# A change to a kernel

A Trainium2 kernel in raw Bass. Each change is traced through the code before it is run; then its result is given, and at the end why.

## The inputs

From the reference program:

~~~python
kernel_name = 'mk_dlrm_tower_d1_rec_r8_b34b01'
~~~

The reference program's inputs, by name, type and shape:

~~~text
r_dense_t: float32 [2048, 256]
ids: int32 [2048, 26]
tbl_0: float32 [1000, 64]
tbl_1: float32 [1000, 64]
tbl_2: float32 [1000, 64]
tbl_3: float32 [125000, 64]
tbl_4: float32 [12500, 64]
tbl_5: float32 [12500, 64]
tbl_6: float32 [12500, 64]
tbl_7: float32 [1000, 64]
tbl_8: float32 [12500, 64]
tbl_9: float32 [12500, 64]
tbl_10: float32 [1000, 64]
tbl_11: float32 [125000, 64]
tbl_12: float32 [125000, 64]
tbl_13: float32 [12500, 64]
tbl_14: float32 [12500, 64]
tbl_15: float32 [1000, 64]
tbl_16: float32 [1250, 64]
tbl_17: float32 [12500, 64]
tbl_18: float32 [1000, 64]
tbl_19: float32 [1000, 64]
tbl_20: float32 [1250, 64]
tbl_21: float32 [1000, 64]
tbl_22: float32 [1000, 64]
tbl_23: float32 [1250, 64]
tbl_24: float32 [1000, 64]
tbl_25: float32 [1250, 64]
W_top1: float32 [768, 512]
b_top1: float32 [512]
W_top2: float32 [512, 256]
b_top2: float32 [256]
W_top3: float32 [256, 1]
L0_rec_Wd: float32 [128, 256]
L0_rec_gd: float32 [128]
L0_rec_bd: float32 [128]
L0_rec_Ws: float32 [128, 64]
L0_rec_gs: float32 [128]
L0_rec_bs: float32 [128]
L0_rec_Wsi: float32 [32, 26]
L0_rec_gsi: float32 [32]
L0_rec_bsi: float32 [32]
L0_rec_Wl: float32 [512, 528]
L0_rec_gl: float32 [512]
L0_rec_bl: float32 [512]
~~~

## The kernel

This version passes the check below. Parts that the changes do not touch are left out, as marked.

~~~python
from contextlib import ExitStack
import numpy as np
import concourse.bass as bass
from concourse import mybir
F32 = mybir.dt.float32
F32R = mybir.dt.float32r
I32 = mybir.dt.int32
ALU = mybir.AluOpType
ACT = mybir.ActivationFunctionType
AX = mybir.AxisListType.X
EPS = 1e-5
VOCAB = [1000, 1000, 1000, 125000, 12500, 12500, 12500, 1000, 12500, 12500, 1000, 125000, 125000,
         12500, 12500, 1000, 1250, 12500, 1000, 1000, 1250, 1000, 1000, 1250, 1000, 1250]
B = 2048
NF = len(VOCAB)
D = 64
E = 128
NP = 32
DD = 256
ML = 512
USED = 384
H1, H2 = 512, 256
SQ = 4
GU = 8
SU = SQ * GU
UB = 4
SB = UB * SU
GB = UB * GU
NB = B // SB
NT = 13
PAIRS = (4, 3, 3, 3)
FIRST = (0, 4, 7, 10)
GN = 2 * NT
NG = NB * GN
HALF = SB // 2
SPAN = 6
UH = SU // 2
UNDER_WAY = 4
SLOTS = NP + 2
KC = 5
NK = 18
NKA = 11
ZROW = NP * SLOTS
PACK = 384
ZPAD = 3 + NP * (SLOTS + 1)
COL_SUM, COL_ONE, COL_ONES = 31, 63, 96
def pair_at(p, k):
    row, slot = divmod(p * SLOTS + 2 + p + k, SLOTS)
    if row >= NP or slot < 2 or slot - 2 == row:
        return None
    return max(row, slot - 2), min(row, slot - 2)
def interaction_rows():
    at = [pair_at(p, k + 1) for k in range(NK) for p in range(NP)]
    taken, rows = set(), []
    for pair in at:
        if pair is None or pair in taken:
            rows.append((-1, NP + 1, NP + 1))
# ... lines 58 to 63 left out
    assert len(taken) == NP * (NP - 1) // 2 and len(rows) == KC * 128
    return rows
def landings(j, one, batches):
    return 16 * len(range(one, 2 * PAIRS[j], UNDER_WAY)) * batches
def samples_of(t):
    return 128 * t // NF, (128 * t + 127) // NF
def parts_of_u(j):
    lo, hi = UH * j, UH * j + UH - 1
    parts = []
    for t in range(NT):
        first, last = samples_of(t)
        if first <= hi and last >= lo:
            parts.append((t, max(first, lo), min(last, hi)))
    assert parts[-1][0] < FIRST[j] + PAIRS[j]
    return parts
def dlrm_kernel(nc, a):
    scratch = nc.dram_tensor("products", (NB, 128, GB, SLOTS), F32, kind="Internal").ap()
    with ExitStack() as ctx:
        def sb(name, shape, dt=F32):
            return ctx.enter_context(nc.sbuf_tensor(name, shape, dt))
        def pb(name):
            return ctx.enter_context(nc.psum_tensor(name, [128, 512], F32))
        def sem(name):
            return ctx.enter_context(nc.semaphore(name))
# ... lines 88 to 133 left out
        index = sb("index", [128, NB, NT, 2], I32)
        rows = sb("rows", [128, UB, GU, D])
        et = sb("et", [128, GU // 2, 128])
        prod = sb("prod", [128, GU, D])
        var_e = sb("var_e", [128, GU])
        var_g = sb("var_g", [128, GU])
        sd_e = sb("sd_e", [128, GU])
        rs_e = sb("rs_e", [128, GU])
        rows_n = sb("rows_n", [128, NT, 2, D])
        ut_high = sb("ut_high", [128, UH * NP], F32R)
# ... lines 144 to 147 left out
        y_rs = sb("y_rs", [E, SU])
        feat = sb("feat", [E, UB, SU, SLOTS])
        zs = sb("zs", [128, 2, GU, SLOTS])
        dense_x = sb("dense_x", [128, DD])
        dt = sb("dt", [128, 2, 128])
        dt_all = sb("dt_all", [128, NB, 2, 128])
        x_stat = sb("x_stat", [128, 6])
        x_mv = sb("x_mv", [128, 2])
        x_sd = sb("x_sd", [128, 1])
        x_rs = sb("x_rs", [128, 1])
        x_hat = sb("x_hat", [128, E])
        x_g = sb("x_g", [128, E])
        x_full = sb("x_full", [128, E])
        zb = sb("zb", [128, ZPAD])
        zc = sb("zc", [128, KC * 128])
        zt_high = sb("zt_high", [128, KC, 128], F32R)
        zt_low = sb("zt_low", [128, KC, 128], F32R)
        l_stat = sb("l_stat", [128, 6])
        l_mv = sb("l_mv", [128, 2])
        l_sd = sb("l_sd", [128, 1])
        l_rs = sb("l_rs", [128, 1])
        z_hat = sb("z_hat", [128, USED])
        hz = sb("hz", [128, 3, 128])
        h1 = sb("h1", [128, 4, 128])
        h2 = sb("h2", [128, 2, 128])
        y_row = sb("y_row", [1, NB, SB])
        eps_col = sb("eps_col", [128, 1])
        p_t, p_q, p_u, p_z, p_a, p_b = (pb(n) for n in ("p_t", "p_q", "p_u", "p_z", "p_a", "p_b"))
        p_y = ctx.enter_context(nc.psum_tensor("p_y", [128, 1024], F32))
        skew = zb[:, 3:3 + NP * (SLOTS + 1)].rearrange("b (p k) -> b p k", k=SLOTS + 1)
        plain = zb[:, 0:ZROW].rearrange("b (p c) -> b p c", c=SLOTS)
        diagonals = skew.rearrange("b p k -> b k p")
        slot_first = plain.rearrange("b p c -> b c p")
        ids_first_in = sem("ids_first_in")
        ids_in = sem("ids_in")
        eye_in = sem("eye_in")
        base_in = sem("base_in")
        first_in = sem("first_in")
        wsi_in = sem("wsi_in")
        fold_in = sem("fold_in")
        w1z_in = sem("w1z_in")
        wl_in = sem("wl_in")
        x_weights_in = sem("x_weights_in")
        top_weights_in = sem("top_weights_in")
        nought_ready = sem("nought_ready")
        wc_done = sem("wc_done")
        wc_ready = sem("wc_ready")
        wy_done = sem("wy_done")
        wsi_ready = sem("wsi_ready")
        bs_picked = sem("bs_picked")
        c_picked = sem("c_picked")
        bias_chain = sem("bias_chain")
        bias_ready = sem("bias_ready")
        prepared = sem("prepared")
        units_ready = sem("units_ready")
        table_loaded = sem("table_loaded")
        bl_done = sem("bl_done")
        bl_ready = sem("bl_ready")
        fold_ready = sem("fold_ready")
        fold_done = sem("fold_done")
        wk_ready = sem("wk_ready")
        wk_summed = sem("wk_summed")
        wk_high_ready = sem("wk_high_ready")
        top_ready = sem("top_ready")
        gathered = [[sem(f"gathered{j}_{one}") for one in range(UNDER_WAY)] for j in range(UB)]
        index_ready = sem("index_ready")
        et_put = sem("et_put")
# ... lines 215 to 232 left out
        zs_ready = sem("zs_ready")
        z_stored = [sem(f"z_stored{m}") for m in range(2)]
        dense_x_in = sem("dense_x_in")
        dt_put = sem("dt_put")
        dt_ready = sem("dt_ready")
        x_done = sem("x_done")
        x_chain = sem("x_chain")
        x_var_ready = sem("x_var_ready")
        x_sd_ready = sem("x_sd_ready")
        x_ready = sem("x_ready")
        xt_done = sem("xt_done")
        xt_ready = sem("xt_ready")
        zb_in = [sem(f"zb_in{quarter}") for quarter in range(UB)]
        read_begun = sem("read_begun")
        sum_put = sem("sum_put")
        zc_ready = sem("zc_ready")
        zt_done = sem("zt_done")
        zt_ready = sem("zt_ready")
        zt_low_ready = sem("zt_low_ready")
        pack_done = sem("pack_done")
        pack_ready = sem("pack_ready")
        l_done = sem("l_done")
        l_stat_ready = sem("l_stat_ready")
        l_var_ready = sem("l_var_ready")
        l_sd_ready = sem("l_sd_ready")
        l_rs_ready = sem("l_rs_ready")
# ... lines 259 to 271 left out
        def after(eng, semaphore, count):
            if not isinstance(count, int) or count > 0:
                eng.wait_ge(semaphore, count)
        def stages(n):
            return n < NB, 1 <= n <= NB, 2 <= n
        def iterations(eng, body, peel=False):
            body(0, 0)
            body(1, 1)
            with eng.Fori(2, NB - 1 if peel else NB) as i:
                body(i, 2)
            if peel:
                body(NB - 1, NB - 1)
            body(NB, NB)
            body(NB + 1, NB + 1)
        def present(n, j):
            units, layer, _ = stages(n)
            return units, (layer if j < 1 else units), (layer if j < 2 else units)
        FOLD = ((0, 1, 2), (3, 4))
        assert [c for chunks in FOLD for c in chunks] == list(range(KC))
        N_FIRST, N_X, N_TOP = 5, 3, 5
        block = ctx.enter_context(nc.Block())
        @block.sync
        def _(sp):
# ... lines 295 to 298 left out
            sp.dma_start(gs_bs[:], a["gs_bs"]).then_inc(first_in, 16)
            sp.dma_start(row_pick[:], a["row_pick"]).then_inc(first_in, 16)
            sp.dma_start(row_mask[:], a["row_mask"]).then_inc(first_in, 16)
            sp.dma_start(eye[:], a["eye"]).then_inc(eye_in, 16)
            sp.dma_start(wsi[:], a["Wsi_rows"]).then_inc(wsi_in, 16)
            sp.dma_start(span_mask[:], a["span_mask"]).then_inc(wsi_in, 16)
            sp.dma_start(ids[:, 1:], a["ids"][:, 1:]).then_inc(ids_in, 16)
            dense = a["dense"].rearrange("(n b) d -> n b d", b=SB)
            def load_dense(i):
                sp.dma_start(dense_x[:], dense[i]).then_inc(dense_x_in, 16)
            def read_quarter(of, quarter, rows=range(SQ)):
                sp.sem_inc(read_begun, 1)
                for s in rows:
                    at = 32 * s + GU * quarter
                    sp.dma_start(plain[at:at + GU],
                                 scratch[of, 32 * s:32 * s + 32, GU * quarter:GU * quarter + GU, :].rearrange("p g c -> g p c")
                                 ).then_inc(zb_in[quarter], 16)
            def body(i, n):
                units, layer, top = stages(n)
                for j in range(UB):
                    if n == 0 and j == 3:
                        load_top()
                    if j == 2 and n < NB - 1:
                        sp.wait_ge(dt_put, i + 1)
                        load_dense(i + 1)
                    if present(n, j)[2]:
                        of, quarter = (i - 1 if j < 2 else i), (j - 2) % UB
                        if n < NB:
                            sp.wait_ge(zs_ready, UB * i + j - 1)
                            sp.dma_start(scratch[of, :, GU * quarter:GU * quarter + GU, :],
                                         zs[:, j % 2]).then_inc(z_stored[j % 2], 16)
                        if j < 2 and n < NB:
                            sp.wait_ge(z_stored[j % 2], 32 * i)
                            read_quarter(of, quarter)
                        if (n, j) == (NB, 1):
                            sp.wait_ge(z_stored[0], 32 * NB)
                            read_quarter(NB - 1, 2)
                            sp.wait_ge(z_stored[1], 32 * NB)
                            read_quarter(NB - 1, 3, range(2))
                        if j == 3:
                            if layer:
                                sp.wait_ge(zc_ready, 2 * i)
                                sp.sem_inc(read_begun, 1)
                            for m in range(2):
                                sp.wait_ge(z_stored[m], 32 * i + 16)
                                read_quarter(of, m)
            load_dense(0)
            sp.dma_start(wd[:], a["WdT"].rearrange("(c p) e -> p c e", p=128)).then_inc(x_weights_in, 16)
            sp.dma_start(gd_b[:], a["gd_rows"]).then_inc(x_weights_in, 16)
            sp.dma_start(bd_b[:], a["bd_rows"]).then_inc(x_weights_in, 16)
            sp.wait_ge(et_put, 1)
            sp.dma_start(w1z[:], a["W1"][0:USED, :].rearrange("(c p) m -> p c m", p=128)).then_inc(w1z_in, 16)
            sp.dma_start(gl_bl[:], a["gl_bl"]).then_inc(w1z_in, 16)
            sp.dma_start(pair_gb[:], a["pair_gb"]).then_inc(fold_in, 16)
            sp.dma_start(masks[:], a["masks"]).then_inc(fold_in, 16)
            sp.wait_ge(et_put, 2)
            sp.dma_start(wl[:], a["Wl_rows"].rearrange("(c p) m -> p c m", p=128)).then_inc(wl_in, 16)
            def load_top():
                sp.dma_start(b1[:], a["b1"]).then_inc(top_weights_in, 16)
                sp.dma_start(w1[:, 3:5, :], a["W1"][ML:ML + DD, :].rearrange("(c p) m -> p c m", p=128)
                             ).then_inc(top_weights_in, 16)
                sp.dma_start(w2[:], a["W2"].rearrange("(c p) m -> p c m", p=128)).then_inc(top_weights_in, 16)
                sp.dma_start(b2[:], a["b2"]).then_inc(top_weights_in, 16)
                sp.dma_start(w3[:], a["W3"]).then_inc(top_weights_in, 16)
# ... lines 363 to 368 left out
        def _(pool):
            for n in range(NB):
                for j in range(UB):
                    k = UB * n + j
                    if k < 2:
                        pool.wait_ge(index_ready, k + 1)
                    elif k == UB:
                        pool.wait_ge(index_ready, 3)
                    after(pool, rows_ready, k - UB + 1)
                    for g in range(2 * PAIRS[j]):
                        if g == 2:
                            after(pool, q_done, k - 1)
                        if g == 4:
                            after(pool, z_done, k - 3)
                        if g >= UNDER_WAY:
                            pool.wait_ge(gathered[j][g % UNDER_WAY], landings(j, g % UNDER_WAY, n) + 16 * (g // UNDER_WAY))
                        t = FIRST[j] + g // 2
                        pool.indirect_dma_start(
                            out=rows[:, j, g, :], out_offset=None, in_=a["table"],
                            in_offset=bass.IndirectOffsetOnAxis(ap=index[:, n, t, g % 2:g % 2 + 1], axis=0),
                        ).then_inc(gathered[j][g % UNDER_WAY], 16)
        @block.tensor
        def _(pe):
            def y_bank(n, h):
                return p_y[:, 512 * h:512 * h + 512] if n < NB else (p_t, p_q)[h][:]
            def hidden_1(n, m, chunks, out, start=True, stop=True):
                for c in chunks:
                    last = nc.tensor.matmul(out, w1[:, c, 128 * m:128 * m + 128],
                                            hz[:, c, :] if c < 3 else dt_all[:, n - 2, c - 3, :],
                                            start=start and c == chunks[0], stop=stop and c == chunks[-1])
                return last
            h1_banks = (p_t[:, 0:128], p_q[:, 0:128], p_z[:, 0:128], p_u[:, 0:128])
            def hidden_2(m, out):
                for c in range(4):
                    last = nc.tensor.matmul(out, w2[:, c, 128 * m:128 * m + 128], h1[:, c, :], start=c == 0, stop=c == 3)
                return last
            def turn_z_hat(i):
                pe.wait_ge(z_hat_ready, i - 1)
                for c in range(3):
                    last = nc.tensor.transpose(p_b[:, 128 * c:128 * c + 128], z_hat[:, 128 * c:128 * c + 128], eye[:])
                last.then_inc(hz_done, 1)
# ... lines 410 to 439 left out
            def body(i, n):
                units, layer, top = stages(n)
                for j in range(UB):
                    k = UB * i + j
                    now, lag1, lag2 = present(n, j)
                    if now:
                        for one in range(UNDER_WAY):
                            pe.wait_ge(gathered[j][one], landings(j, one, i + 1))
                        after(pe, et_ready, k)
                        for m in range(PAIRS[j]):
# ... lines 450 to 460 left out
                    if lag1:
# ... lines 462 to 464 left out
                        after(pe, ut_low_ready, k - 1)
                        of = (j - 1) % UB
                        parts = parts_of_u(of)
                        nc.tensor.matmul(p_u[:], nought[:, 0:128], nought[:], start=True, stop=False)
                        for at, (t, lo, hi) in enumerate(parts):
                            w = SPAN * t - samples_of(t)[0]
                            last = nc.tensor.matmul(
                                p_u[:, NP * (lo - UH * of):NP * (hi + 1 - UH * of)],
                                rows_n[:, t, :, :].rearrange("r h d -> r (h d)"),
                                wsi_c[:, w + lo:w + hi + 1, :].rearrange("r s p -> r (s p)"),
                                start=False, stop=at == len(parts) - 1)
                        last.then_inc(u_done, 1)
                    if now:
# ... lines 478 to 517 left out
                    if j == 3 and layer:
                        if n == 1:
                            pe.wait_ge(wk_summed, 1)
                        pe.wait_ge(zc_ready, 2 * i if n < NB else 2 * NB + 1)
                        if units:
                            pe.wait_ge(xt_ready, i + 1)
# ... lines 524 to 537 left out
                    if lag2:
                        pe.wait_ge(y_ready, UB * NB + 1 if (n, j) == (NB, 1) else k - 1)
                        pe.wait_ge(xt_ready, i if j < 2 else i + 1)
                        after(pe, zs_ready, k - 2)
                        for g in range(GU):
                            for s in range(SQ):
                                f = feat[:, (j - 2) % UB, GU * s + g, :]
                                last = nc.tensor.matmul(p_z[32 * s:32 * s + 32, SLOTS * g:SLOTS * g + SLOTS],
                                                        f[:, 2:SLOTS], f, start=True, stop=True)
                        last.then_inc(z_done, 1)
                    if n == 0 and j == 1:
# ... lines 549 to 607 left out
                    if j == 2 and n == NB + 1:
                        for c in range(4):
                            pe.wait_ge(h1_part_ready[c], 1)
                            for m, of in enumerate((p_y[:, 0:128], p_a[:, 128:256])):
                                last = nc.tensor.matmul(of, w2[:, c, 128 * m:128 * m + 128], h1[:, c, :],
                                                        start=c == 0, stop=c == 3)
                                if c == 3:
# ... lines 615 to 622 left out
        def _(act):
            def relu_1(m, of, signal=h1_ready):
                nc.scalar.activation(h1[:, m, :], of, ACT.Relu, bias=b1z[:, m:m + 1]).then_inc(signal, 1)
            def relu_2(m, of):
                nc.scalar.activation(h2[:, m, :], of[:, 128 * m:128 * m + 128], ACT.Relu, bias=b2[:, m:m + 1]).then_inc(h2_ready, 1)
            def put_out(i, of):
                nc.scalar.copy(y_row[:, i - 2, :], of[0:1, 256:384]).then_inc(out_ready, 1)
            act.wait_ge(units_ready, 1)
            nc.scalar.activation(x_sd[:], eps_col[:], ACT.Sqrt).then_inc(table_loaded, 1)
            act.wait_ge(table_loaded, 1)
            def body(i, n):
                units, layer, top = stages(n)
                for j in range(UB):
# ... lines 636 to 644 left out
                        after(act, out_done, i - 2)
                        relu_2(0, p_b)
                        relu_2(1, p_b)
                    if j == 0 and top and n < NB:
                        act.wait_ge(l_var_ready, i - 1)
                        nc.scalar.activation(l_sd[:], l_mv[:, 1:2], ACT.Sqrt, bias=eps_col[:]).then_inc(l_sd_ready, 1)
                    if lag1 and n < NB:
                        act.wait_ge(u_done, k)
                        after(act, y_done, k - 1)
                        nc.scalar.copy(ut_high[:], p_u[:]).then_inc(ut_high_ready, 1)
                    if j == 3 and layer:
                        for quarter in range(UB):
                            act.wait_ge(zb_in[quarter], 64 * i)
                        act.wait_ge(sum_put, i)
                        after(act, pack_done, i - 1)
                        upto = NK if n < NB else NKA
                        nc.scalar.copy(zc[:, 0:upto * NP].rearrange("b (k p) -> b k p", p=NP), diagonals[:, 0:upto, :]
                                       ).then_inc(zc_ready, 1)
                        if n < NB:
                            nc.scalar.copy(zc[:, NK * NP:].rearrange("b (k p) -> b k p", p=NP), slot_first[:, 0:2, :]
                                           ).then_inc(zc_ready, 1)
                    if j == 0 and units:
                        act.wait_ge(dt_put, i + 1)
                        after(act, x_done, i)
                        nc.scalar.copy(dt[:].rearrange("d c b -> d (c b)"), p_a[:, 0:DD]).then_inc(dt_ready, 1)
                        nc.scalar.copy(dt_all[:, i].rearrange("d c b -> d (c b)"), p_a[:, 0:DD]).then_inc(dt_ready, 1)
                    if j == 0 and top and n < NB:
                        act.wait_ge(hz_done, i - 1)
                        nc.scalar.copy(hz[:].rearrange("d c b -> d (c b)"), p_b[:, 0:USED]).then_inc(hz_ready, 1)
# ... lines 674 to 694 left out
                    if lag1:
                        act.wait_ge(y_done, k)
                        after(act, y_summed, k - 1)
                        if n < NB:
                            nc.scalar.activation(y_sq[:].rearrange("e b p -> e (b p)"), p_y[:], ACT.Square).then_inc(sq_ready, 1)
                        else:
                            for h, of in enumerate((p_t, p_q)):
                                nc.scalar.activation(y_sq[:, UH * h:UH * h + UH].rearrange("e b p -> e (b p)"), of[:], ACT.Square
                                                     ).then_inc(sq_ready, 1)
                    if j == 0 and n == NB:
                        act.wait_ge(y_summed, UB * NB + 1)
                        nc.scalar.activation(y_sd[:], y_sum[:], ACT.Sqrt, bias=eps_col[:], scale=1.0 / NP).then_inc(y_sd_ready, 1)
                    if lag2:
                        act.wait_ge(z_done, k - 1)
                        after(act, z_stored[j % 2], 16 * (2 * i + (j - 2) // 2))
                        nc.scalar.copy(zs[:, j % 2].rearrange("r g c -> r (g c)"), p_z[:, 0:GU * SLOTS]).then_inc(zs_ready, 1)
                    if lag2 and n == NB:
                        act.wait_ge(zs_ready, k - 1)
                        act.dma_start(scratch[NB - 1, :, GU * (2 + j):GU * (3 + j), :], zs[:, j]).then_inc(z_stored[j], 16)
                    if j == 3 and n == NB - 1:
                        act.wait_ge(u_done, UB * NB)
# ... lines 716 to 725 left out
                    if (n, j) in ((0, 3), (1, 1)):
                        if n == 1:
                            act.wait_ge(wk_summed, 1)
                        for c in range(KC - 1) if n == 0 else (KC - 1,):
                            act.wait_ge(wk_ready, c + 1)
                            nc.scalar.copy(wk_high[:, c, :], wk[:, c, :]).then_inc(wk_high_ready, 1)
                    if j == 1 and n == NB or j == 0 and n == NB + 1:
                        act.wait_ge(l_var_ready, i - 1)
                        nc.scalar.activation(l_sd[:], l_mv[:, 1:2], ACT.Sqrt, bias=eps_col[:]).then_inc(l_sd_ready, 1)
                        act.wait_ge(hz_done, i - 1)
                        nc.scalar.copy(hz[:].rearrange("d c b -> d (c b)"), p_b[:, 0:USED]).then_inc(hz_ready, 1)
                    if j == 1 and n == NB:
                        act.wait_ge(z_stored[1], 32 * NB)
                        for s in range(2, SQ):
                            at = 32 * s + GU * 3
                            act.dma_start(plain[at:at + GU],
                                          scratch[NB - 1, 32 * s:32 * s + 32, GU * 3:GU * UB, :].rearrange("p g c -> g p c")
                                          ).then_inc(zb_in[3], 16)
                    if j == 0 and n == NB + 1:
                        act.wait_ge(out_done, NB - 1)
                        put_out(NB, p_y[0:1, 512:])
                    if j == 2 and n == NB + 1:
                        act.wait_ge(h1_part_done, 1)
                        relu_1(0, p_t[:, 0:128], h1_part_ready[0])
                        act.wait_ge(h1_part_done, 3)
                        relu_1(2, p_z[:, 0:128], h1_part_ready[2])
                    if j == 3 and n == NB + 1:
                        act.wait_ge(h2_part_done, 1)
                        relu_2(0, p_y)
                        act.wait_ge(out_done, NB)
# ... lines 756 to 758 left out
        def _(dve):
# ... lines 760 to 763 left out
            nc.vector.tensor_tensor(index[:, 0, PAIRS[0]:, :], ids[:, 0, PAIRS[0]:, :], row_base[:, PAIRS[0]:, :], ALU.add
                                    ).then_inc(index_ready, 1)
            nc.vector.memset(eps_col[:], EPS).then_inc(prepared, 1)
            nc.vector.memset(gram[:], 0.0).then_inc(prepared, 1)
            nc.vector.memset(nought[:].bitcast(F32), 0.0).then_inc(nought_ready, 1)
            dve.wait_ge(wc_done, 1)
            nc.vector.tensor_copy(wc[:], p_b[:, 0:D]).then_inc(wc_ready, 1)
            nc.vector.tensor_scalar(wc_gs[:], p_b[:, 0:D].unsqueeze(1).to_broadcast([E, 2, D]), gs_bs[:, 0:1], None,
                                    ALU.mult).then_inc(wc_ready, 1)
            nc.vector.tensor_scalar(bs_pick[:], row_pick[:], gs_bs[:, 1:2], None, ALU.mult).then_inc(bs_picked, 1)
            nc.vector.memset(feat[:, :, :, 1], 1.0).then_inc(prepared, 1)
            nc.vector.memset(zb[:], 0.0).then_inc(prepared, 1)
            dve.wait_ge(wy_done, 1)
            nc.vector.tensor_copy(wy_high[:], p_t[:, 0:E]).then_inc(bias_chain, 1)
            for h in range(2):
                nc.vector.tensor_scalar(gram[D * h:D * h + D, D * h:D * h + D], p_q[D * h:D * h + D, 0:D], 1.0 / E,
                                        None, ALU.mult).then_inc(prepared, 1)
            dve.wait_ge(bias_chain, 1)
            nc.vector.tensor_tensor(wy_low[:], p_t[:, 0:E], wy_high[:].bitcast(F32), ALU.subtract).then_inc(prepared, 1)
            dve.wait_ge(wsi_in, 32)
            nc.vector.tensor_reduce(wsi_sum[:], wsi[:], AX, ALU.add).then_inc(prepared, 1)
            dve.wait_ge(prepared, 8)
            nc.vector.scalar_tensor_tensor(out=wsi_m[:], in0=wsi_sum[:].unsqueeze(2).to_broadcast([128, NT, NP]),
                                           scalar=-1.0 / NP, in1=wsi[:], op0=ALU.mult, op1=ALU.add).then_inc(prepared, 1)
            dve.wait_ge(prepared, 9)
            nc.vector.sem_inc(units_ready, 1)
            nc.vector.tensor_tensor(wsi_c[:].rearrange("r (t s) p -> r t s p", s=SPAN),
# ... lines 791 to 815 left out
            def prepare_fold():
                dve.wait_ge(fold_in, 32)
                for n, (u, v) in enumerate(((0, 1), (0, 3), (1, 2), (2, 3))):
                    nc.vector.tensor_tensor(pair_x[:, n, :], pair_gb[:, u, :], pair_gb[:, v, :], ALU.mult).then_inc(prepared, 1)
                dve.wait_ge(prepared, 13)
                for c in range(KC):
                    nc.vector.tensor_scalar(fold[:, c, :], masks[:, 0, c, :], pair_x[:, 1, c:c + 1], None, ALU.mult
                                            ).then_inc(prepared, 1)
                for m in (1, 2):
                    dve.wait_ge(prepared, 13 + KC * m)
                    for c in range(KC):
                        nc.vector.scalar_tensor_tensor(
                            out=fold[:, c, :], in0=masks[:, m, c, :], scalar=pair_x[:, m + 1, c:c + 1],
                            in1=fold[:, c, :], op0=ALU.mult, op1=ALU.add).then_inc(prepared, 1)
                dve.wait_ge(prepared, 28)
                nc.vector.sem_inc(fold_ready, 1)
                nc.vector.memset(skew[:, NP - 1:NP, 17], 1.0).then_inc(prepared, 1)
            def prepare_layers(part):
                if part == 0:
                    dve.wait_ge(bl_done, 1)
                    nc.vector.tensor_copy(bl_w1[:], p_b[:, 0:4]).then_inc(bl_ready, 1)
                    dve.wait_ge(w1z_in, 32)
                    for c in range(3):
                        nc.vector.tensor_scalar(w1[:, c, :], w1z[:, c, :], gl_bl[:, 0, c:c + 1], None, ALU.mult
                                                ).then_inc(prepared, 1)
                elif part == 1:
                    dve.wait_ge(wl_in, 16)
                    for c in range(KC):
                        nc.vector.tensor_scalar(wk[:, c, :], wl[:, c, :], pair_x[:, 0, c:c + 1], None, ALU.mult
                                                ).then_inc(wk_ready, 1)
                elif part == 2:
                    dve.wait_ge(fold_done, 1)
                    dve.wait_ge(wk_ready, KC)
                    nc.vector.tensor_tensor(wk[:, KC - 1, :], wk[:, KC - 1, :], p_b[:], ALU.add).then_inc(wk_summed, 1)
                    lower((0, 1))
                elif part == 3:
                    lower((2, 3))
                    dve.wait_ge(top_weights_in, 16 * N_TOP)
                    dve.wait_ge(bl_ready, 1)
                    nc.vector.tensor_tensor(b1z[:], bl_w1[:], b1[:], ALU.add).then_inc(prepared, 1)
                else:
                    lower((4,))
                    dve.wait_ge(prepared, 38)
                    nc.vector.sem_inc(top_ready, 1)
            def lower(chunks):
                for c in chunks:
                    dve.wait_ge(wk_high_ready, c + 1)
                    nc.vector.tensor_tensor(wk_low[:, c, :], wk[:, c, :], wk_high[:, c, :].bitcast(F32), ALU.subtract
                                            ).then_inc(prepared, 1)
            def relu_1(m, of, signal=h1_ready):
                nc.vector.tensor_scalar(h1[:, m, :], of, b1z[:, m:m + 1], 0.0, ALU.add, ALU.max).then_inc(signal, 1)
            def relu_2(m, of):
                nc.vector.tensor_scalar(h2[:, m, :], of[:, 128 * m:128 * m + 128], b2[:, m:m + 1], 0.0, ALU.add, ALU.max
                                        ).then_inc(h2_ready, 1)
            def normalize_layer(i):
                dve.wait_ge(l_done, i - 1)
                nc.vector.bn_stats(l_stat[:], p_b[:]).then_inc(l_stat_ready, 1)
                dve.wait_ge(top_weights_in, 16 * N_TOP)
                dve.wait_ge(l_stat_ready, i - 1)
                nc.vector.bn_aggr(l_mv[:], l_stat[:]).then_inc(l_var_ready, 1)
                dve.wait_ge(l_sd_ready, i - 1)
                nc.vector.reciprocal(l_rs[:], l_sd[:]).then_inc(l_rs_ready, 1)
                dve.wait_ge(l_rs_ready, i - 1)
                nc.vector.tensor_scalar(z_hat[:], p_b[:, 0:USED], l_mv[:, 0:1], l_rs[:], ALU.subtract, ALU.mult
                                ).then_inc(z_hat_ready, 1)
            def body(i, n):
                units, layer, top = stages(n)
                for j in range(UB):
# ... lines 884 to 914 left out
                        relu_2(0, p_y[:, 512:])
                        relu_2(1, p_y[:, 512:])
                    if j == 2 and n == NB + 1:
                        dve.wait_ge(h1_part_done, 2)
                        relu_1(1, p_q[:, 0:128], h1_part_ready[1])
                        dve.wait_ge(h1_part_done, 4)
                        relu_1(3, p_u[:, 0:128], h1_part_ready[3])
                    if j == 3 and n == NB + 1:
                        dve.wait_ge(h2_part_done, 2)
                        relu_2(1, p_a)
                    if j == 3 and n == NB:
                        for quarter in range(UB):
                            dve.wait_ge(zb_in[quarter], 64 * NB)
                        dve.wait_ge(pack_done, NB - 1)
                        nc.vector.tensor_copy(zc[:, NKA * NP:NK * NP].rearrange("b (k p) -> b k p", p=NP), diagonals[:, NKA:NK, :]
                                              ).then_inc(zc_ready, 1)
                        nc.vector.tensor_copy(zc[:, NK * NP:].rearrange("b (k p) -> b k p", p=NP), slot_first[:, 0:2, :]
                                              ).then_inc(zc_ready, 1)
                    if j == 3 and layer:
                        dve.wait_ge(pack_done, i)
                        after(dve, l_done, i - 1)
                        nc.vector.tensor_copy(zt_high[:, KC - 1, :], p_b[:, PACK:PACK + 128]).then_inc(pack_ready, 1)
                        dve.wait_ge(pack_ready, i)
                        nc.vector.tensor_tensor(zt_low[:, KC - 1, :], p_b[:, PACK:PACK + 128],
                                                zt_high[:, KC - 1, :].bitcast(F32), ALU.subtract).then_inc(zt_low_ready, 1)
                        dve.wait_ge(zt_ready, i)
                        nc.vector.tensor_tensor(zt_low[:, 0:KC - 1, :].rearrange("r c b -> r (c b)"), p_a[:],
                                                zt_high[:, 0:KC - 1, :].rearrange("r c b -> r (c b)").bitcast(F32),
                                                ALU.subtract).then_inc(zt_low_ready, 1)
                    if lag1:
                        if n < NB:
                            dve.wait_ge(sq_ready, k)
                            nc.vector.tensor_reduce(y_sum[:], y_sq[:], AX, ALU.add).then_inc(y_summed, 1)
                        else:
                            for h in range(2):
                                dve.wait_ge(sq_ready, UB * NB + h)
# ... lines 951 to 961 left out
                    if lag1:
# ... lines 963 to 966 left out
                        if n < NB:
                            nc.vector.tensor_tensor(feat[:, (j - 1) % UB, :, 2:SLOTS], p_y[:].rearrange("e (b p) -> e b p", p=NP),
                                                    y_rs[:].unsqueeze(2).to_broadcast([E, SU, NP]), ALU.mult).then_inc(y_ready, 1)
                        else:
                            for h, of in enumerate((p_t, p_q)):
                                nc.vector.tensor_tensor(feat[:, UB - 1, UH * h:UH * h + UH, 2:SLOTS],
                                                        of[:].rearrange("e (b p) -> e b p", p=NP),
                                                        y_rs[:, UH * h:UH * h + UH].unsqueeze(2).to_broadcast([E, UH, NP]),
                                                        ALU.mult).then_inc(y_ready, 1)
                    if j == 0 and units:
                        dve.wait_ge(x_sd_ready, i + 1)
                        nc.vector.reciprocal(x_rs[:], x_sd[:]).then_inc(x_chain, 1)
                        dve.wait_ge(x_chain, 4 * i + 2)
                        nc.vector.tensor_scalar(x_hat[:], p_a[:, 0:E], x_mv[:, 0:1], x_rs[:], ALU.subtract, ALU.mult
                                                ).then_inc(x_chain, 1)
                        dve.wait_ge(x_chain, 4 * i + 3)
                        nc.vector.tensor_tensor(x_g[:], x_hat[:], gd_b[:], ALU.mult).then_inc(x_chain, 1)
                        dve.wait_ge(x_chain, 4 * i + 4)
                        nc.vector.tensor_tensor(x_full[:], x_g[:], bd_b[:], ALU.add).then_inc(x_ready, 1)
                    if j == 3 and units:
                        after(dve, zc_ready, 2 * i)
                        nc.vector.tensor_reduce(skew[:, NP - 1:NP, 16], x_full[:], AX, ALU.add).then_inc(sum_put, 1)
                    if n == 0 and j == 1:
                        prepare_fold()
                    if n == 0 and 1 <= j < 3 or n == 1 and j == 0:
                        prepare_layers(j - 1 if n == 0 else 2)
                    if n == 1 and 1 <= j < 3:
                        prepare_layers(j + 2)
            iterations(dve, body, peel=True)
_TABLES = [f"tbl_{f}" for f in range(NF)]
def kernel(**inputs):
    import concourse.bacc as _bacc
    from concourse.bass_utils import run_bass_kernel_spmd as _run
    x = {k: np.asarray(v) for k, v in inputs.items()}
# ... lines 1001 to 1005 left out
    bsi = np.concatenate([x["L0_rec_bsi"], np.array([0.0, 0.0], np.float32)])
    at = np.arange(NT * 128)
    wsi_rows = x["L0_rec_Wsi"].T[at % NF].reshape(NT, 128, NP).transpose(1, 0, 2)
    nth = at // NF - np.repeat([samples_of(t)[0] for t in range(NT)], 128)
    span_mask = (nth[:, None] == np.arange(SPAN)).astype(np.float32).reshape(NT, 128, SPAN).transpose(1, 0, 2)
    ids = x["ids"].reshape(NB, 2, 2, UB, GU, NF).transpose(0, 1, 3, 2, 4, 5).reshape(NB, 2, NT, 128).transpose(3, 0, 2, 1)
    masks = np.zeros((3, KC * 128, 128), np.float32)
    for n, (col, p, q) in enumerate(pairs):
        if col < 0:
            continue
        if q < NP:
            masks[0, n, COL_ONES + p] = 1.0
            masks[1, n, COL_ONES + q] = 1.0
            masks[2, n, COL_ONE] = float(E)
        else:
            masks[1, n, COL_SUM] = 1.0
    row_pick = np.zeros((128, 2, D), np.float32)
# ... lines 1023 to 1026 left out
    def cols(v):
        return v.reshape(-1, 128).T
    arrays = {
        "ids": ids,
# ... lines 1031 to 1056 left out
    a = {k: nc.dram_tensor(f"in_{k}", v.shape, mybir.dt.from_np(v.dtype), kind="ExternalInput").ap()
         for k, v in arrays.items()}
    a["out"] = nc.dram_tensor("out_y", (B, 1), F32, kind="ExternalOutput").ap()
    dlrm_kernel(nc, a)
    r = _run(nc, [{f"in_{k}": v for k, v in arrays.items()}], core_ids=[0])
    return r.results[0]["out_y"]
~~~

## The check

Each version is built for the chip and then run in the instruction-level simulator with its race detector on. The run must end, and the outputs must be finite and agree with the reference within bounds. A version can fail by a data race, a semaphore race, a deadlock, NaN or inf, wrong values, a read of memory that it has not written, or a refusal by the build. The simulator fills memory that was never written with NaN and refuses most reads of bytes that still belong to an earlier tile.

## Change 1, to the kernel above

~~~diff
--- before.py
+++ after.py
@@ -159,6 +159,7 @@
         x_g = sb("x_g", [128, E])
         x_full = sb("x_full", [128, E])
         zb = sb("zb", [128, ZPAD])
+        zb_end = sb("zb_end", [128, ZPAD])
         zc = sb("zc", [128, KC * 128])
         zt_high = sb("zt_high", [128, KC, 128], F32R)
         zt_low = sb("zt_low", [128, KC, 128], F32R)
@@ -174,10 +175,11 @@
         eps_col = sb("eps_col", [128, 1])
         p_t, p_q, p_u, p_z, p_a, p_b = (pb(n) for n in ("p_t", "p_q", "p_u", "p_z", "p_a", "p_b"))
         p_y = ctx.enter_context(nc.psum_tensor("p_y", [128, 1024], F32))
-        skew = zb[:, 3:3 + NP * (SLOTS + 1)].rearrange("b (p k) -> b p k", k=SLOTS + 1)
-        plain = zb[:, 0:ZROW].rearrange("b (p c) -> b p c", c=SLOTS)
-        diagonals = skew.rearrange("b p k -> b k p")
-        slot_first = plain.rearrange("b p c -> b c p")
+        def views(buffer):
+            skew = buffer[:, 3:3 + NP * (SLOTS + 1)].rearrange("b (p k) -> b p k", k=SLOTS + 1)
+            plain = buffer[:, 0:ZROW].rearrange("b (p c) -> b p c", c=SLOTS)
+            return skew, plain, skew.rearrange("b p k -> b k p"), plain.rearrange("b p c -> b c p")
+        every_batch, last_batch = views(zb), views(zb_end)
         ids_first_in = sem("ids_first_in")
         ids_in = sem("ids_in")
         eye_in = sem("eye_in")
@@ -199,6 +201,7 @@
         bias_chain = sem("bias_chain")
         bias_ready = sem("bias_ready")
         prepared = sem("prepared")
+        zb_end_clear = sem("zb_end_clear")
         units_ready = sem("units_ready")
         table_loaded = sem("table_loaded")
         bl_done = sem("bl_done")
@@ -308,6 +311,7 @@
                 sp.dma_start(dense_x[:], dense[i]).then_inc(dense_x_in, 16)
             def read_quarter(of, quarter, rows=range(SQ)):
                 sp.sem_inc(read_begun, 1)
+                plain = (last_batch if isinstance(of, int) and of == NB - 1 else every_batch)[1]
                 for s in rows:
                     at = 32 * s + GU * quarter
                     sp.dma_start(plain[at:at + GU],
@@ -321,6 +325,9 @@
                     if j == 2 and n < NB - 1:
                         sp.wait_ge(dt_put, i + 1)
                         load_dense(i + 1)
+                    if j == 3 and n == NB - 1:
+                        sp.wait_ge(z_stored[0], 32 * i + 16)
+                        read_quarter(i, 0)
                     if present(n, j)[2]:
                         of, quarter = (i - 1 if j < 2 else i), (j - 2) % UB
                         if n < NB:
@@ -335,13 +342,16 @@
                             read_quarter(NB - 1, 2)
                             sp.wait_ge(z_stored[1], 32 * NB)
                             read_quarter(NB - 1, 3, range(2))
-                        if j == 3:
+                        if j == 3 and n < NB - 1:
                             if layer:
                                 sp.wait_ge(zc_ready, 2 * i)
                                 sp.sem_inc(read_begun, 1)
                             for m in range(2):
                                 sp.wait_ge(z_stored[m], 32 * i + 16)
                                 read_quarter(of, m)
+                        if j == 3 and n == NB - 1:
+                            sp.wait_ge(z_stored[1], 32 * i + 16)
+                            read_quarter(of, 1)
             load_dense(0)
             sp.dma_start(wd[:], a["WdT"].rearrange("(c p) e -> p c e", p=128)).then_inc(x_weights_in, 16)
             sp.dma_start(gd_b[:], a["gd_rows"]).then_inc(x_weights_in, 16)
@@ -380,8 +390,6 @@
                             after(pool, q_done, k - 1)
                         if g == 4:
                             after(pool, z_done, k - 3)
-                        if g >= UNDER_WAY:
-                            pool.wait_ge(gathered[j][g % UNDER_WAY], landings(j, g % UNDER_WAY, n) + 16 * (g // UNDER_WAY))
                         t = FIRST[j] + g // 2
                         pool.indirect_dma_start(
                             out=rows[:, j, g, :], out_offset=None, in_=a["table"],
@@ -658,6 +666,7 @@
                         act.wait_ge(sum_put, i)
                         after(act, pack_done, i - 1)
                         upto = NK if n < NB else NKA
+                        _, _, diagonals, slot_first = every_batch if n < NB else last_batch
                         nc.scalar.copy(zc[:, 0:upto * NP].rearrange("b (k p) -> b k p", p=NP), diagonals[:, 0:upto, :]
                                        ).then_inc(zc_ready, 1)
                         if n < NB:
@@ -738,7 +747,7 @@
                         act.wait_ge(z_stored[1], 32 * NB)
                         for s in range(2, SQ):
                             at = 32 * s + GU * 3
-                            act.dma_start(plain[at:at + GU],
+                            act.dma_start(last_batch[1][at:at + GU],
                                           scratch[NB - 1, 32 * s:32 * s + 32, GU * 3:GU * UB, :].rearrange("p g c -> g p c")
                                           ).then_inc(zb_in[3], 16)
                     if j == 0 and n == NB + 1:
@@ -773,6 +782,7 @@
             nc.vector.tensor_scalar(bs_pick[:], row_pick[:], gs_bs[:, 1:2], None, ALU.mult).then_inc(bs_picked, 1)
             nc.vector.memset(feat[:, :, :, 1], 1.0).then_inc(prepared, 1)
             nc.vector.memset(zb[:], 0.0).then_inc(prepared, 1)
+            nc.vector.memset(zb_end[:], 0.0).then_inc(zb_end_clear, 1)
             dve.wait_ge(wy_done, 1)
             nc.vector.tensor_copy(wy_high[:], p_t[:, 0:E]).then_inc(bias_chain, 1)
             for h in range(2):
@@ -829,7 +839,9 @@
                             in1=fold[:, c, :], op0=ALU.mult, op1=ALU.add).then_inc(prepared, 1)
                 dve.wait_ge(prepared, 28)
                 nc.vector.sem_inc(fold_ready, 1)
-                nc.vector.memset(skew[:, NP - 1:NP, 17], 1.0).then_inc(prepared, 1)
+                nc.vector.memset(every_batch[0][:, NP - 1:NP, 17], 1.0).then_inc(prepared, 1)
+                dve.wait_ge(zb_end_clear, 1)
+                nc.vector.memset(last_batch[0][:, NP - 1:NP, 17], 1.0).then_inc(zb_end_clear, 1)
             def prepare_layers(part):
                 if part == 0:
                     dve.wait_ge(bl_done, 1)
@@ -926,6 +938,7 @@
                         for quarter in range(UB):
                             dve.wait_ge(zb_in[quarter], 64 * NB)
                         dve.wait_ge(pack_done, NB - 1)
+                        _, _, diagonals, slot_first = last_batch
                         nc.vector.tensor_copy(zc[:, NKA * NP:NK * NP].rearrange("b (k p) -> b k p", p=NP), diagonals[:, NKA:NK, :]
                                               ).then_inc(zc_ready, 1)
                         nc.vector.tensor_copy(zc[:, NK * NP:].rearrange("b (k p) -> b k p", p=NP), slot_first[:, 0:2, :]
@@ -985,6 +998,7 @@
                         nc.vector.tensor_tensor(x_full[:], x_g[:], bd_b[:], ALU.add).then_inc(x_ready, 1)
                     if j == 3 and units:
                         after(dve, zc_ready, 2 * i)
+                        skew = (last_batch if n == NB - 1 else every_batch)[0]
                         nc.vector.tensor_reduce(skew[:, NP - 1:NP, 16], x_full[:], AX, ALU.add).then_inc(sum_put, 1)
                     if n == 0 and j == 1:
                         prepare_fold()
~~~

### Trace

1. Hunks in order.
 - `zb_end`: a new SBUF buffer [128, ZPAD].
 - `views`: `skew`, `plain`, `diagonals` and `slot_first` become two tuples, `every_batch` on `zb` and `last_batch` on `zb_end`.
 - `zb_end_clear`: a new semaphore.
 - `read_quarter`: picks the destination by `of`; still increments `zb_in[quarter]`.
 - SP body, n == NB-1, j == 3: quarter 0 is read before that trip's store.
 - SP body, n == NB-1, j == 3: the `zc_ready` wait, one `read_begun` increment and the two-read loop give way to a read of quarter 1 alone.
 - Pool: the wait on `gathered[j][g % UNDER_WAY]` is removed.
 - ACT: views chosen by n for `zc`; quarter 3's last two DMAs go to `zb_end`.
 - DVE: a memset of `zb_end`, a second 1.0 at column 17, last-batch views for the tail copies, and the `sum_put` target chosen by n.

2. Constants. SU = 32, SB = 128, NB = 16, SLOTS = 34, ZROW = 1088, ZPAD = 3 + 32·35 = 1123. `zb_end` takes 4492 bytes per partition. Several allocations are left out, so the total cannot be formed, and the growth is small.

3. Pool removal. With PAIRS[0] = 4, g runs 0..7, so `gathered[0][0]` gets increments from g = 0 and g = 4, now both in flight. Could a wait pass on a mixture? PE waits `landings(j, one, i + 1)`. For j = 0, one = 0, batch 0 that is 16·2 = 32, the whole of what has been issued. For j = 1, one = 2, only g = 2 exists and the count is 16. The next batch's gathers into slot j are held by `after(pool, rows_ready, k - UB + 1)`; at k = 4 that is 1, a sign that the slot was consumed. The increment of `rows_ready` lies in unprinted lines, but its wait is unchanged. The Trainium skill's page on DMA warns that two DMAs sharing one semaphore make an intermediate count meaningless; here only the full count is waited on. Destinations `rows[:, j, g, :]` are distinct. The printed lines show no fault here.

4. Which `of` values are seen by `read_quarter`? The line `if j == 2 and n < NB - 1` would load dense[16] from a loop reaching i = 15, so SP's iterations must be peeled, though the call itself is left out. In the loop, `of` is a register expression, i ≤ 14, and the choice is `every_batch`. At i = 15, j = 0 and 1, `of` = 14 goes to `zb`; at j = 3, `of` = 15 goes to `zb_end`. At n = 16 both reads use NB-1 = 15 and go to `zb_end`. ACT's layer at n = 15 reads `zb` (batch 14), and at n = 16 reads `zb_end` (batch 15). The buffers match the batches.

5. Initial contents of `zb_end`. The DVE memset writes all of it. `dve.wait_ge(zb_end_clear, 1)` in `prepare_fold` at n = 0, j = 1 precedes the later DVE work that produces `feat` and `y_ready`. PE, ACT and SP reach batch 15's reads through that chain, so the DMA lands after the memset. Row 31, column 17 sits at 3 + 31·35 + 17 = 1105 and column 16 at 1104, both past 1088, so no `plain` DMA touches them. The second increment of `zb_end_clear` has no waiter, but DVE performs many waited instructions before `sum_put` reaches 16, which ACT awaits before reading. No unwritten word appears.

6. `sum_put` at i = 15: `after(dve, zc_ready, 30)` remains, then the write goes to `zb_end`. ACT at n = 16 waits `sum_put` ≥ 16. The counts hold.

7. `read_begun`: at n = 15, j = 3 it formerly grew by 3 (one after `zc_ready`, two in reads) and now grows by 2. No printed line waits on it; unprinted lines cannot be judged.

8. `z_stored[0]` for the early read. Batch 0 stores once at j = 2, and each later batch stores at j = 0 and j = 2. After batch 15, j = 2 the count is 16·(2·15 + 1) = 496 = 32·15 + 16. The wait needs 496, and the store was issued by SP in the j = 2 trip. Data in `scratch[15]`, quarter 0, has landed before it is read. There is no deadlock.

9. `zb_in[0]`. Each quarter read adds 4·16 = 64. ACT at n = 15, j = 3 waits `act.wait_ge(zb_in[quarter], 64 * i)`, so `zb_in[0]` ≥ 960, meant to be the reads of batches 0..14. Can batch 15's reads add to it first? Before the change, `sp.wait_ge(zc_ready, 2 * i)` with i = 15 preceded quarter 0's read of the same batch. `zc_ready` = 30 needs the ACT copies after that wait, so no batch 15 increment could arrive before it. That wait is now gone.

10. Is there a substitute order? The early read waits only `z_stored[0]` ≥ 496. That follows the j = 2 store, which waits `zs_ready` ≥ 4·15 + 2 - 1 = 61. ACT makes the 61st `zs` copy in its j = 2 trip, before its j = 3 trip where the `zb_in` waits stand. SP can therefore issue batch 15's quarter 0 reads while ACT has not reached `zb_in[0]` ≥ 960.

11. Does anything else show that batch 14's quarter 0 reads have completed by then? They were issued at n = 14, j = 3 with `zb_in[0]` as their only completion signal. The printed waits on it are ACT's at j == 3 with `layer` and DVE's at n == 16. ACT's previous wait, at n = 14, asked for 896 = batches 0..13. SP waits on `zs_ready`, `dt_put` and `z_stored` in between, none incremented by those four DMAs. Being on SP's queue does not order their increments: the Trainium skill states that completion is not FIFO per issuing engine. So from 896, the 64 needed may come from batch 14's four DMAs or from batch 15's four. Different increments can meet this wait.

12. Quarter 1 for comparison. Its read waits `z_stored[1]` ≥ 496, whose store waits `zs_ready` ≥ 62. ACT makes that copy in its j = 3 trip under `if lag2`, after the layer block holding the `zb_in` waits. Batch 15's quarter 1 increments thus come after ACT's wait. Quarters 2 and 3 of batch 15 come later still. Only quarter 0 is exposed.

13. End of the run. DVE at n = 16 waits 64·16 = 1024 on every quarter, and all reads sum to that: quarter 3 gets 32 from SP's `range(2)` and 32 from ACT. ACT waits the same totals. No hang.

14. Weighing. Buffers, views, initial values and the Pool removal hold in the printed lines. The early quarter 0 read does not: `zb_in[0]` is incremented for batch 15 with no order against ACT's wait for 960. In simulated timing batch 14's reads likely land long before, so wrong values are improbable; the missing order exists on every schedule. The forecast is that the race detector reports a semaphore race on `zb_in[0]` near batch 15.

Verdict before the run: it fails with a semaphore race (chance of passing: 10 in 100).

### Result

The version failed with a semaphore race.

~~~text
SemaphoreRace: SP (I-284) increments semaphore 181:zb_in0 from 960 to 976 and is not ordered after Activation (I-3570)'s wait for it >= 960, which can be met by SP (I-228) (incremented it to 912), SP (I-233) (incremented it to 928), SP (I-238) (incremented it to 944), SP (I-243) (incremented it to 960) and also by SP (I-233) (incremented it to 928), SP (I-238) (incremented it to 944), SP (I-243) (incremented it to 960) and this update: on hardware the wait may pass after either.
~~~

## Trying a fix

Steps 9 to 11 found this: I-284 is batch 15's quarter 0 read, 960 to 976; I-3570 is ACT's `64 * i` at i = 15; I-228 to I-243 are batch 14's reads. SP must see those land first; waiting on `zc_ready` would undo the early read.

~~~diff
--- before.py
+++ after.py
@@ -327,4 +327,5 @@
                         load_dense(i + 1)
                     if j == 3 and n == NB - 1:
+                        sp.wait_ge(zb_in[0], 64 * i)
                         sp.wait_ge(z_stored[0], 32 * i + 16)
                         read_quarter(i, 0)
~~~

SP's wait for 960 puts batch 15's increments after all those that ACT's wait counts, so only batch 14's reads can meet it. Those reads were issued a trip earlier on SP and need nothing later, so no deadlock follows from the new wait. Totals stay at 1024. What remains is a hidden fault: a left-out wait on `read_begun`, now one short, or the unawaited second increment of `zb_end_clear`. Passing is likely. Chance of passing: 83 in 100.

The patched version passed the check.

The run confirms that the ordered early read passes; the patched version was not run on a chip. It removes the fault that the message reports and keeps both the early read and the second buffer. SP now holds that read, and its queue behind it, until batch 14's quarter 0 lands. "SP must see those land first" is too strong: a semaphore of its own for batch 15's quarter 0 reads would also do, if the waits of ACT and DVE for 1024 on `zb_in[0]` were changed to match. The `read_begun` risk was a guess at left-out lines.

## Why change 1 failed

The deciding rule is the message's: different sets of increments must not be able to meet one wait. Before the change, `sp.wait_ge(zc_ready, 2 * i)` kept it by ordering batch 15's increments after ACT's wait; the patch orders them after the increments which that wait counts, and either order is enough. Harm on a chip is unclear. By the Trainium skill's DMA page an increment lands after every earlier write of its engine; if the store uses all 16 engines, its full count may already cover batch 14's reads.

The trace in hindsight. The forecast was right. Steps 9 and 10 decided it; their numbers recount correctly. Step 11 is false in "SP waits on `zs_ready`, `dt_put` and `z_stored` in between": `dt_put` is waited only at j == 2 with `n < NB - 1`, so between the two quarter 0 reads only `zs_ready` and `z_stored` are waited. Its conclusion stands for the checker, but it left out the page's strongly ordered increments. The result settles that the missing order is reported although batch 15's store was waited for. Step 8 says "batch" where only "trip" is true: batch 0 also stores under `z_stored[0]` at j = 0 of trip 1; its count of 496 is right. Step 3 relied on the unprinted increment of `rows_ready`, step 4 on SP's unprinted `iterations` call; step 7 left unprinted waits open. The patched version passes with the Pool wait still removed and with `read_begun` still one short of its former total.

To carry over. When a DMA read is moved ahead of a wait because it has a new buffer, check whether it still increments the old buffer's semaphore, and whether a consumer's count for the earlier batch can now be met by it.
